# A change to a kernel

A Trainium2 kernel in Tile for eight cores. Each change is traced through the code before it is run; then its result is given, and at the end why.

## The inputs

From the reference program:

~~~python
kernel_name = 'mk_adj_resnorm_d2_adj_r2_a623fd'
_drawn_inputs = setup_float32
def setup_float32(seed: int=0):
    np.random.seed(seed)
    _w = jnp.asarray
    def _rec_inputs():
        import jax
        import jax.numpy as jnp
        _gk = jax.random.key(0)
        x = -0.000929 + 1 * jax.random.normal(jax.random.fold_in(_gk, 1), (8192, 64), jnp.float32)
        _a = jax.random.bernoulli(jax.random.fold_in(_gk, 2), 0.000488281, (8192, 8192))
        _a = jnp.logical_or(_a, jnp.swapaxes(_a, -1, -2))
        _a = jnp.logical_or(_a, jnp.eye(8192, dtype=bool))
        _af = _a.astype(jnp.float32)
        adj = _af
        return (x, adj)
    x, adj = _rec_inputs()
    def _L0_gnn_setup():
        import jax, jax.numpy as jnp
        import numpy as np
        N, D_IN, D_OUT = (8192, 64, 64)
        AVG_DEG = 32.0
        L2_EPS = 1e-12
        key = jax.random.key(0)
        kx, ka, kw, kb = jax.random.split(key, 4)
        X = jax.random.normal(kx, (N, D_IN), dtype=jnp.float32)
        adj = (jax.random.uniform(ka, (N, N)) < AVG_DEG / N).astype(jnp.float32)
        bound = 1.0 / np.sqrt(2 * D_IN)
        W = jax.random.uniform(kw, (2 * D_IN, D_OUT), dtype=jnp.float32, minval=-bound, maxval=bound)
        b = jax.random.uniform(kb, (D_OUT,), dtype=jnp.float32, minval=-bound, maxval=bound)
        return {'X': X, 'adj': adj, 'W': W, 'b': b}
    _L0_gnn_all = _L0_gnn_setup()
    _L0_gnn_in = {k: v for k, v in _L0_gnn_all.items() if k in ('W', 'b')}
    del _L0_gnn_all
    def _L1_gnn_setup():
        import jax, jax.numpy as jnp
        import numpy as np
        N = 8192
        F = 64
        O = 64
        key = jax.random.key(0)
        k1, k2, k3 = jax.random.split(key, 3)
        features = jax.random.normal(k1, (N, F), dtype=jnp.float32)
        adj = jax.random.uniform(k2, (N, N), dtype=jnp.float32)
        W = jax.random.normal(k3, (O, 2 * F), dtype=jnp.float32)
        return {'features': features, 'adj': adj, 'W': W}
    _L1_gnn_all = _L1_gnn_setup()
    _L1_gnn_in = {k: v for k, v in _L1_gnn_all.items() if k in ('W',)}
    del _L1_gnn_all
    return {'x': x, 'adj': adj, 'L0_gnn_W': _L0_gnn_in['W'], 'L0_gnn_b': _L0_gnn_in['b'], 'L1_gnn_W': _L1_gnn_in['W']}
def setup_float32(seed=0):
    import zlib
    import numpy as np
    out = dict(_drawn_inputs(seed))
    spreads = {}
    factors = {'L0_gnn_b': 2.874}
    for name, (base, spread) in spreads.items():
        noise = np.random.default_rng([zlib.crc32(name.encode()), seed]).standard_normal(out[name].shape)
        drawn = base * np.exp(spread * noise) if base else spread * noise
        out[name] = jnp.asarray(drawn.astype(out[name].dtype))
    for name, factor in factors.items():
        out[name] = (out[name] * factor).astype(out[name].dtype)
    return out
def setup_inputs():
    return {k: jnp.asarray(v).astype(jnp.bfloat16) for k, v in setup_float32(0).items()}
~~~

## The kernel

This version passes the check below.

~~~python
from concourse import mybir, masks
import concourse.bass as bass
def input_shard_spec():
    return {"adj": (("core_a", "core_b", "hbm"), None), "x": (("core_a", "core_b", "hbm"), None)}
def kernel(tc, ins, outs):
    nc = tc.nc
    bf, f32 = mybir.dt.bfloat16, mybir.dt.float32
    OP = mybir.AluOpType
    AF = mybir.ActivationFunctionType
    x, adj, W0, b0, W1 = (ins[k] for k in ("x", "adj", "L0_gnn_W", "L0_gnn_b", "L1_gnn_W"))
    out = outs[0]
    GROUPS = [list(range(8))]
    NB = 32
    adj_v = adj[:, :].rearrange("(g i rb) (a c) -> rb g a i c", g=4, i=32, rb=8, a=4)
    x_v = x[:, :].rearrange("(p r) f -> p (r f)", p=128)
    out_v = out[:, :].rearrange("(c p r) f -> p c (r f)", c=8, p=128)
    ENG = {mybir.EngineType.DVE, mybir.EngineType.PE, mybir.EngineType.Activation, mybir.EngineType.Pool}
    with (
        tc.tile_pool(name="const", bufs=1) as cp,
        tc.tile_pool(name="ld", bufs=4) as lp,
        tc.tile_pool(name="adjT", bufs=1) as ap_,
        tc.tile_pool(name="work", bufs=3) as wp,
        tc.tile_pool(name="pset", bufs=1, space=bass.MemoryType.PSUM) as pset,
        tc.tile_pool(name="pacc", bufs=2, space=bass.MemoryType.PSUM) as pacc,
        tc.tile_pool(name="pm", bufs=2, space=bass.MemoryType.PSUM) as pm,
    ):
        xo = cp.tile([128, 8, 64], bf, name="xo")
        w0s = cp.tile([64, 2, 64], bf, name="w0s")
        w1r = cp.tile([64, 128], bf, name="w1r")
        bias = cp.tile([128, 64], bf, name="bias")
        nc.sync.dma_start(out=xo[:].rearrange("p t f -> p (t f)"), in_=x_v)
        nc.scalar.dma_start(out=w0s[:], in_=W0[:, :].rearrange("(t k) n -> k t n", t=2))
        eps = cp.tile([128, 1], f32, name="eps")
        warm = cp.tile([128, 1], f32, name="warm")
        nc.vector.memset(eps[:], 1e-5)
        nc.scalar.activation(out=warm[:], in_=eps[:], func=AF.Sqrt)
        yall = [cp.tile([128, 8, 64], bf, name=f"ya{k}") for k in range(8)]
        xw = cp.tile([128, 8, 8, 65], bf, name="xw")
        og = [cp.tile([128, 8, 256], bf, name=f"og{h}") for h in range(2)]
        xwo = cp.tile([128, 8, 65], bf, name="xwo")
        z0 = cp.tile([128, 8, 64], f32, name="z0")
        d2 = cp.tile([128, 8], f32, name="d2")
        e2 = cp.tile([128, 8], f32, name="e2")
        identb = cp.tile([128, 128], bf, name="identb")
        identf = cp.tile([128, 128], f32, name="identf")
        zero = cp.tile([128, 128], bf, name="zero")
        wcen = cp.tile([64, 64], f32, name="wcen")
        w1t = cp.tile([64, 64], bf, name="w1t")
        w1c = cp.tile([64, 64], f32, name="w1c")
        ob = [cp.tile([128, 4, 64], bf, name=f"ob{h}") for h in range(2)]
        cc_cm = tc.collective(replica_groups=GROUPS, shared_outs=[y[:] for y in yall] + [xw[:], og[0][:], og[1][:]], sems=11)
        ms_cm = tc.manual_schedule(engines=ENG)
        cc = cc_cm.__enter__()
        ms_cm.__enter__()
        masks.make_identity(nc, identb[:])
        masks.make_identity(nc, identf[:])
        nc.gpsimd.memset(xwo[:, :, 64:65], 1.0)
        nc.vector.memset(zero[:], 0.0)
        xto_p = pset.tile([64, 8, 128], bf, name="xto_p", tag="s0")
        xto = cp.tile([64, 8, 128], bf, name="xto")
        for k in range(8):
            nc.tensor.transpose(out=xto_p[:, k, :], in_=xo[:, k, :], identity=identb[:])
        nc.scalar.copy(out=xto[:, 0:4, :], in_=xto_p[:, 0:4, :])
        nc.vector.tensor_copy(out=xto[:, 4:8, :], in_=xto_p[:, 4:8, :])
        zo_p = [pset.tile([128, 8, 64], f32, name=f"zo_p{t}", tag=f"s{1 + t}") for t in range(2)]
        for t in range(2):
            for k in range(8):
                nc.tensor.matmul(out=zo_p[t][:, k, :], lhsT=xto[:, k, :], rhs=w0s[:, 1 - t, :], start=True, stop=True)
        nc.scalar.copy(out=xwo[:, 0:4, 0:64], in_=zo_p[0][:, 0:4, :])
        nc.vector.tensor_copy(out=xwo[:, 4:8, 0:64], in_=zo_p[0][:, 4:8, :])
        inc = cc.remote_dma_broadcast_einops(
            xw[:].rearrange("p e k f -> p (e k f)"), xwo[:].rearrange("p k f -> p (k f)"), remote_sem=cc.sems[8],
            repeat="R (m e) f -> S (R m) (e f)", sizes={"e": 8},
        )
        cc.wait_inc(cc.sems[8], inc, acquire=[xw[:]])
        nc.scalar.dma_start(out=bias[:], in_=b0[None, :].to_broadcast([128, 64]))
        nc.scalar.dma_start(out=w1r[:], in_=W1[:, :])
        def setup2():
            nc.vector.tensor_tensor(
                out=z0[:], in0=zo_p[1][:], in1=bias[:].unsqueeze(1).to_broadcast([128, 8, 64]), op=OP.add
            )
            st, mv = cp.tile([64, 6], f32, name="wst"), cp.tile([64, 2], f32, name="wmv")
            nc.vector.bn_stats(out=st[:], in_=w1r[:, 64:128])
            nc.vector.bn_aggr(out=mv[:], in_=st[:])
            nc.vector.tensor_scalar(out=wcen[:], in0=w1r[:, 64:128], scalar1=mv[:, 0:1], scalar2=None, op0=OP.subtract)
            w1p = pm.tile([64, 64], bf, name="w1p", tag="m")
            nc.tensor.transpose(out=w1p[:], in_=w1r[:, 0:64], identity=identb[0:64, 0:64])
            w1q = pm.tile([64, 64], f32, name="w1q", tag="m")
            nc.tensor.transpose(out=w1q[:], in_=wcen[:], identity=identf[0:64, 0:64])
            nc.scalar.copy(out=w1t[:], in_=w1p[:])
            nc.scalar.copy(out=w1c[:], in_=w1q[:])
            for j in range(4):
                acc2.append(pset.tile([128, 512], f32, name=f"acc2{j}", tag=f"s{j}"))
                nc.tensor.matmul(out=acc2[j][:, 0:128], lhsT=zero[:], rhs=zero[:], start=True, stop=False, skip_group_check=True)
        acc2 = []
        def a2(rb):
            return acc2[rb // 2][:, 64 * (rb % 2):64 * (rb % 2) + 64]
        adjT = [ap_.tile([128, NB, 128], f32, name=f"aT{k}") for k in range(8)]
        aTb = [
            t[:].rearrange("p t i -> p (t i)").bitcast(bf).rearrange("p (t i two) -> p t i two", t=NB, two=2) for t in adjT
        ]
        st8 = [dict() for _ in range(8)]
        def wt(rb, name, shape, dt=f32):
            st8[rb][name] = wp.tile(shape, dt, name=name)
            return st8[rb][name]
        def load_t(rb, g):
            A = lp.tile([128, 1024], f32, name="A")
            nc.sync.dma_start(out=A[:].bitcast(bf), in_=adj_v[rb, g])
            st8[rb][g] = A
        def tr(rb, g, lo=0, hi=NB):
            nc.vector.transpose(
                out=adjT[rb][:, lo:hi, 32 * g:32 * g + 32],
                in_=st8[rb][g][:].rearrange("p (q b) -> p b q", b=NB)[:, lo:hi, :],
            )
        def l1(rb, lo=0, hi=64):
            if lo == 0:
                st8[rb]["acc"] = pacc.tile([128, 65], f32, name="acc")
                nc.tensor.matmul(out=st8[rb]["acc"][:], lhsT=identb[:], rhs=xwo[:, rb, :], start=True, stop=False)
            acc = st8[rb]["acc"]
            for r in range(lo, hi):
                nc.tensor.matmul(
                    out=acc[:], lhsT=aTb[rb][:, r // 2, :, r % 2], rhs=xw[:, r // 8, r % 8, :], start=False, stop=(r == 63)
                )
        def ln_a(rb, fast):
            acc = st8[rb]["acc"]
            d1, z, zr = wt(rb, "d1", [128, 1]), wt(rb, "z", [128, 64]), wt(rb, "zr", [128, 64])
            sq, ss, rn = wt(rb, "sq", [128, 64]), wt(rb, "ss", [128, 1]), wt(rb, "rn", [128, 1])
            nc.vector.tensor_scalar(out=d1[:], in0=acc[:, 64:65], scalar1=1.0, scalar2=None, op0=OP.max)
            nc.vector.scalar_tensor_tensor(out=z[:], in0=z0[:, rb, :], scalar=d1[:], in1=acc[:, 0:64], op0=OP.mult, op1=OP.add)
            nc.scalar.activation(out=zr[:], in_=z[:], func=AF.Relu)
            if fast:
                nc.vector.scalar_tensor_tensor(out=sq[:], in0=z[:], scalar=0.0, in1=z[:], op0=OP.max, op1=OP.mult, accum_out=ss[:])
            else:
                nc.scalar.activation(out=sq[:], in_=zr[:], func=AF.Square, accum_out=ss[:])
            nc.scalar.activation(out=rn[:], in_=ss[:], func=AF.Sqrt)
            nc.scalar.copy(out=d2[:, rb:rb + 1], in_=acc[:, 64:65])
            nc.gpsimd.tensor_scalar(out=e2[:, rb:rb + 1], in0=d2[:, rb:rb + 1], scalar1=d2[:, rb:rb + 1], scalar2=1e-5, op0=OP.mult, op1=OP.mult)
        def ln_b(rb):
            u, n, e1 = wt(rb, "u", [128, 64]), wt(rb, "n", [128, 1]), wt(rb, "e1", [128, 1])
            s = st8[rb]
            nc.vector.scalar_tensor_tensor(out=n[:], in0=s["d1"][:], scalar=1e-12, in1=s["rn"][:], op0=OP.mult, op1=OP.max)
            nc.vector.tensor_scalar(out=e1[:], in0=n[:], scalar1=n[:], scalar2=1e-5, op0=OP.mult, op1=OP.mult)
            nc.vector.scalar_tensor_tensor(out=u[:], in0=xo[:, rb, :], scalar=n[:], in1=s["zr"][:], op0=OP.mult, op1=OP.add)
        def ln_c(rb):
            s = st8[rb]
            st, rs = wt(rb, "st", [128, 6]), wt(rb, "rs", [128, 1])
            nc.vector.bn_stats(out=st[:], in_=s["u"][:].unsqueeze(2).to_broadcast([128, 64, 2]))
            nc.scalar.activation(out=rs[:], in_=st[:, 2:3], func=AF.Sqrt, scale=1.0 / 64, bias=s["e1"][:])
        def ln_d(rb):
            nc.vector.reciprocal(out=st8[rb]["rs"][:], in_=st8[rb]["rs"][:])
        def pe_t(rb):
            ut_p = pm.tile([64, 128], f32, name="ut_p", tag="m")
            nc.tensor.transpose(out=ut_p[:], in_=st8[rb]["u"][:], identity=identf[:])
            ut = wt(rb, "ut", [64, 128])
            nc.scalar.copy(out=ut[:], in_=ut_p[:])
        def pe_y(rb):
            y_p = pm.tile([128, 64], f32, name="y_p", tag="m")
            nc.tensor.matmul(out=y_p[:], lhsT=st8[rb]["ut"][:], rhs=w1c[:], start=True, stop=True)
            ymine = wt(rb, "ymine", [128, 64], bf)
            nc.scalar.activation(out=ymine[:], in_=y_p[:], func=AF.Copy, scale=st8[rb]["rs"][:])
            ya = yall[rb]
            inc = cc.remote_dma_broadcast_einops(
                ya[:].rearrange("p e f -> p (e f)"), ymine[:], remote_sem=cc.sems[rb],
                repeat="R (m e) f -> S (R m) (e f)", sizes={"e": 8},
            )
            cc.wait_inc(cc.sems[rb], inc, acquire=[ya[:]])
        def pe_s0(rb):
            s = st8[rb]
            rd, x1s = wt(rb, "rd", [128, 1]), wt(rb, "x1s", [128, 64], bf)
            nc.gpsimd.tensor_scalar(out=rd[:], in0=s["rs"][:], scalar1=d2[:, rb:rb + 1], scalar2=None, op0=OP.mult)
            nc.gpsimd.tensor_scalar(
                out=x1s[:], in0=s["u"][:], scalar1=s["st"][:, 1:2], scalar2=rd[:], op0=OP.subtract, op1=OP.mult
            )
        def pe_s1(rb):
            xst_p = pm.tile([64, 128], bf, name="xst_p", tag="m")
            nc.tensor.transpose(out=xst_p[:], in_=st8[rb]["x1s"][:], identity=identb[:])
            xst = wt(rb, "xst", [64, 128], bf)
            nc.scalar.copy(out=xst[:], in_=xst_p[:])
        def pe_s2(rb):
            xst = st8[rb]["xst"]
            nc.tensor.matmul(out=a2(rb), lhsT=xst[:], rhs=w1t[:], start=False, stop=False, skip_group_check=True)
            nc.tensor.matmul(out=a2(rb), lhsT=xst[:], rhs=identb[0:64, 0:64], start=False, stop=False, skip_group_check=True)
        def l2(k, rb):
            for e in range(8):
                r = 8 * e + k
                nc.tensor.matmul(
                    out=a2(rb), lhsT=aTb[rb][:, r // 2, :, r % 2], rhs=yall[k][:, e, :],
                    start=False, stop=(k == 7 and e == 7), skip_group_check=True,
                )
        for rb in range(8):
            for g in range(4):
                load_t(rb, g)
        def run(kq):
            for k, q in kq:
                l2(k, q)
        done = set()
        for t in range(8):
            p, pp = t - 1, t - 2
            early, was_early = p >= 3, pp >= 3
            todo = [(k, q) for k in range(pp + 1 if t >= 4 else pp) for q in range(p + 1) if (k, q) not in done]
            if t == 7:
                todo, rest = todo[:9], todo[9:] + [(k, 7) for k in range(6)]
            done.update(todo)
            if t == 1:
                setup2()
            if was_early:
                ln_d(pp)
            tr(t, 0)
            if was_early:
                pe_t(pp)
            if p >= 0:
                l1(p, 0, 20)
            if pp >= 0:
                if not was_early:
                    pe_t(pp)
                    ln_d(pp)
            if p >= 0 and not was_early:
                l1(p, 20, 40)
            if pp >= 0:
                pe_y(pp)
                pe_s0(pp)
            if p >= 0:
                l1(p, 20 if was_early else 40, 64)
            tr(t, 1)
            if pp >= 0:
                pe_s1(pp)
                run(todo[:2])
                pe_s2(pp)
            run(todo[2:])
            if p >= 0 and early:
                ln_a(p, p == 6)
            tr(t, 2)
            if p >= 0:
                if early:
                    ln_b(p)
                else:
                    ln_a(p, False)
            if t < 7:
                if early:
                    ln_c(p)
                tr(t, 3)
                if p >= 0 and not early:
                    ln_b(p)
                    ln_c(p)
        for c in range(4):
            tr(7, 3, 8 * c, 8 * c + 8)
            if c == 0:
                ln_c(6)
                pe_t(6)
            l1(7, 16 * c, 16 * c + 16)
        ln_d(6)
        pe_y(6)
        ln_a(7, True)
        run(rest[:5])
        ln_b(7)
        pe_s0(6)
        pe_t(7)
        ln_c(7)
        ln_d(7)
        run(rest[5:7])
        pe_y(7)
        pe_s0(7)
        pe_s1(6)
        run(rest[7:8])
        pe_s2(6)
        run(rest[8:])
        run([(6, q) for q in range(5)])
        pe_s1(7)
        run([(6, q) for q in range(5, 7)])
        pe_s2(7)
        run([(6, 7)])
        run([(7, q) for q in range(8)])
        n2 = [dict() for _ in range(4)]
        def stat(j):
            s = n2[j]
            s["st"] = cp.tile([128, 2, 3], f32, name=f"st2{j}")
            s["rs"] = cp.tile([128, 2], f32, name=f"rs2{j}")
            s["nb"] = cp.tile([128, 2], f32, name=f"nb2{j}")
            nc.vector.bn_stats(
                out=s["st"][:].rearrange("p h c -> p (h c)"), in_=acc2[j][:, 0:128].rearrange("p (h f) -> p f h", h=2)
            )
            for h in range(2):
                nc.scalar.activation(
                    out=s["rs"][:, h:h + 1], in_=s["st"][:, h, 2:3], func=AF.Sqrt, scale=1.0 / 64,
                    bias=e2[:, 2 * j + h:2 * j + h + 1],
                )
        def norm(j):
            s = n2[j]
            nc.vector.reciprocal(out=s["rs"][:], in_=s["rs"][:])
            if j < 3:
                nc.vector.scalar_tensor_tensor(
                    out=s["nb"][:], in0=s["st"][:, :, 1], scalar=-1.0, in1=s["rs"][:], op0=OP.mult, op1=OP.mult
                )
            for h in range(2):
                o = ob[j // 2][:, 2 * (j % 2) + h, :]
                if h == 0 or j == 3:
                    nc.vector.tensor_scalar(
                        out=o, in0=a2(2 * j + h), scalar1=s["st"][:, h, 1:2], scalar2=s["rs"][:, h:h + 1],
                        op0=OP.subtract, op1=OP.mult,
                    )
                else:
                    nc.scalar.activation(
                        out=o, in_=a2(2 * j + h), func=AF.Identity, scale=s["rs"][:, h:h + 1], bias=s["nb"][:, h:h + 1]
                    )
        def send(h):
            inc = cc.remote_dma_broadcast_einops(
                og[h][:], ob[h][:].rearrange("p a f -> p (a f)"), remote_sem=cc.sems[9 + h], repeat="R p f -> S p R f"
            )
            cc.wait_inc(cc.sems[9 + h], inc, acquire=[og[h][:]])
            nc.sync.dma_start(out=out_v[:, :, 256 * h:256 * h + 256], in_=og[h][:])
        stat(0)
        stat(1)
        norm(0)
        stat(2)
        norm(1)
        send(0)
        stat(3)
        norm(2)
        norm(3)
        send(1)
        ms_cm.__exit__(None, None, None)
        cc_cm.__exit__(None, None, None)
~~~

## The check

Each version is built for the chip and then run in the instruction-level simulator with its race detector on. The run must end, and the outputs must be finite and agree with the reference within bounds. A version can fail by a data race, a semaphore race, a deadlock, NaN or inf, wrong values, a read of memory that it has not written, or a refusal by the build. The simulator fills memory that was never written with NaN and refuses most reads of bytes that still belong to an earlier tile. Tile gives a tile its slot at its first write; tiles of one tag take their slots in the order in which the code first writes them, while other ready work may be reordered; a deadlock over slots is found when the kernel is built.

## Change 1, to the kernel above

~~~diff
--- before.py
+++ after.py
@@ -1,5 +1,6 @@
 from concourse import mybir, masks
 import concourse.bass as bass
+from concourse.libnrt import PhysicalAddress, get_dma_mask_from_physical, logical_to_physical_core_id
 def input_shard_spec():
     return {"adj": (("core_a", "core_b", "hbm"), None), "x": (("core_a", "core_b", "hbm"), None)}
 def kernel(tc, ins, outs):
@@ -303,10 +304,17 @@
                         out=o, in_=a2(2 * j + h), func=AF.Identity, scale=s["rs"][:, h:h + 1], bias=s["nb"][:, h:h + 1]
                     )
         def send(h):
-            inc = cc.remote_dma_broadcast_einops(
-                og[h][:], ob[h][:].rearrange("p a f -> p (a f)"), remote_sem=cc.sems[9 + h], repeat="R p f -> S p R f"
-            )
-            cc.wait_inc(cc.sems[9 + h], inc, acquire=[og[h][:]])
+            for arm in tc.SwitchCoreId([mybir.EngineType.Pool], n=128):
+                rank = arm.logical % 8
+                dst = logical_to_physical_core_id(arm.logical - rank)
+                to = PhysicalAddress.from_phys(dst)
+                mask = get_dma_mask_from_physical(int(arm) % 128, dst)
+                cc.remote_dma(
+                    og[h][:, rank, :], ob[h][:].rearrange("p a f -> p (a f)"), remote_sem=cc.sems[9 + h],
+                    pid=to.pnc, routing_id=to.rid, dma_engine_mask=mask,
+                )
+                if rank == 0:
+                    cc.wait_inc(cc.sems[9 + h], 8 * bin(mask).count("1"), acquire=[og[h][:]])
             nc.sync.dma_start(out=out_v[:, :, 256 * h:256 * h + 256], in_=og[h][:])
         stat(0)
         stat(1)
~~~

### Trace

1. The diff, in order.
 - The import hunk adds `PhysicalAddress`, `get_dma_mask_from_physical` and `logical_to_physical_core_id`. It touches no buffer.
 - The `send` hunk removes `remote_dma_broadcast_einops` from `ob[h]` to `og[h]` and the wait on `cc.sems[9 + h]` for the returned `inc`.
 - It adds a switch over the core id on Pool with 128 arms. Each arm has one `cc.remote_dma` into `og[h][:, rank, :]`, addressed to `arm.logical - rank`.
 - It adds a `wait_inc` for `8 * bin(mask).count("1")`, traced only in arms with `rank == 0`.
 - `nc.sync.dma_start(out=out_v..., in_=og[h][:])` is unchanged and stays outside the switch.

2. Names and shapes. `og[h]` is `[128, 8, 256]` bf16, so `og[h][:, rank, :]` is `[128, 256]`. `ob[h]` is `[128, 4, 64]`, rearranged to `[128, 256]`. Both hold 512 bytes per partition, in the same dtype. `rank` is a Python number from 0 to 7, because `arm.logical % 8` is taken per arm, so the last slice is elements 1792:2048 of 2048. This closes in bounds.

3. Operands. The transfer is SBUF to SBUF with no cast. The partition comes from dim 0 on both sides, and the row slice is 256 contiguous elements. Nothing touches PSUM, so Pool may issue it. No new tile or tag is allocated.

4. Does `ob[h]` hold complete data at each send? `norm(0)` writes `ob[0][:, 0, :]` and `[:, 1, :]`. `norm(1)` writes `[:, 2, :]` and `[:, 3, :]`, and `send(0)` follows in code. `norm(2)` and `norm(3)` fill `ob[1]` before `send(1)`. The source access covers all four slots, so Tile sees the dependency from the VectorE and ScalarE writers. This closes.

5. Destination, by hand.
 - Core 0: `rank` = 0, `dst` is the physical id of logical 0, and the target is its own `og[h][:, 0, :]`.
 - Core 3: `rank` = 3, the logical target is 3 - 3 = 0, slice `[:, 3, :]`.
 - Core 7: `rank` = 7, the logical target is 7 - 7 = 0, slice `[:, 7, :]`.
 
 Eight disjoint slices therefore land on logical core 0. Together they cover all 2048 elements per partition there, and the order matches `(c p r)` with c = 8. Core 0's layout is right.

6. Semaphore values on core 0. The passing code took `inc` from the helper, while here the count is computed. If a mask has m bits, the wait is 8m. Eight senders reach exactly 8m provided each sender's mask towards core 0 also has m bits. The mask is computed per sender from `int(arm) % 128` and `dst`, and `get_dma_mask_from_physical` is not printed, so equality across senders cannot be read from the lines. The verdict does not rest on it.

7. Could `sems[9]` and `sems[10]` be confused? `send(0)` uses sem 9 and `send(1)` uses sem 10. `sems=11` gives indices 0 to 10. Sems 0 to 7 serve `ya` and 8 serves `xw`. No wait counts another transfer's increments, so this closes.

8. Does the output DMA on core 0 wait for data? The wait has `acquire=[og[h][:]]`, and the sync DMA reads the same `og[h][:]`. The acquire covers the whole tile, so the DMA is ordered behind the wait in core 0's arm. The Trainium skill's DMA page says only the full increment means all data landed, and 8m is that full count when the masks agree. Core 0 closes on that condition.

9. Is there a crossing with a transpose on the crossbar? The only transposes are `nc.vector.transpose` and `nc.tensor.transpose`, and no DMA transposes are issued. The remote-write hang condition needs crossbar transposes, so this closes.

10. Who writes `og[h]` on core 3?
 - The passing code broadcast from all eight cores to all eight cores, so each core's `og[h]` received eight slices.
 - After the change every `remote_dma` has `dst` equal to the group's rank 0.
 - Core 3's own arm writes `og[h][:, 3, :]` on core 0. Cores 0, 1, 2, 4, 5, 6 and 7 also write to core 0.
 - There is no memset or local copy into `og`. The only other mentions are its allocation, its listing in `shared_outs`, the `acquire` of the wait and the read by the output DMA.
 
 No byte of core 3's `og[0]` or `og[1]` is ever written.

11. Does core 3 still read it? `nc.sync.dma_start(out=out_v[:, :, 256 * h:256 * h + 256], in_=og[h][:])` is outside the arm and outside `if rank == 0`, so it runs on all eight cores. On core 3 it reads 128 partitions × 2048 bf16 elements and stores them to `out`. The same holds for cores 1, 2, 4, 5, 6 and 7. The removed wait was those cores' only gate on `og[h]`, and the removed broadcast was their only source.

12. Could those cores' outputs be irrelevant? `input_shard_spec` names only `adj` and `x`, and nothing in the kernel marks `out` as belonging to core 0. `out_v` spans all eight c blocks on each core, so each core is written as the producer of a full output. Even if only core 0's copy were compared, the read of unwritten SBUF on seven cores would remain, and the check lists that as a failure in itself.

13. Could it hang instead? Non-zero cores have no wait on sems 9 or 10 and receive no increments there. Core 0 receives eight senders' increments, and none of those senders waits on core 0 at this stage. No cycle appears.

14. Ranking. Certain on every schedule is the read of never-written `og[h]` on seven cores, first met at the output DMA of `send(0)`. With the NaN fill, the same bytes hold NaN on those cores. Only possible is a mask-count mismatch on core 0. The remaining doubt is whether the check looks at anything beyond core 0. The forecast is a failure by a read of unwritten memory.

Verdict before the run: it reads memory that it has not written, or goes out of bounds (chance of passing: 30 in 100).

### Result

The version read memory that it had not written, or went out of bounds.

~~~text
concourse.bass_interp.WorkerFailure: Worker process crashed during simulation: 2 (exit code 1), 3 (exit code 1), 4 (exit code 1), 5 (exit code 1), 7 (exit code 1)
Worker 2 raised RuntimeError: Attempt to read data for sbuf tensor og0_134 (id: 21) accessed memory that's uninitialized
(The other workers' errors are in this exception's `raised`, and on stderr.)
~~~

## Why change 1 failed

Another version passed the same check. Against the failing version:

~~~diff
--- before.py
+++ after.py
@@ -49,12 +49,14 @@
         w1t = cp.tile([64, 64], bf, name="w1t")
         w1c = cp.tile([64, 64], f32, name="w1c")
         ob = [cp.tile([128, 4, 64], bf, name=f"ob{h}") for h in range(2)]
-        cc_cm = tc.collective(replica_groups=GROUPS, shared_outs=[y[:] for y in yall] + [xw[:], og[0][:], og[1][:]], sems=11)
         ms_cm = tc.manual_schedule(engines=ENG)
-        cc = cc_cm.__enter__()
         ms_cm.__enter__()
         masks.make_identity(nc, identb[:])
         masks.make_identity(nc, identf[:])
+        for h in range(2):
+            nc.vector.memset(og[h][:], 0.0)
+        cc_cm = tc.collective(replica_groups=GROUPS, shared_outs=[y[:] for y in yall] + [xw[:], og[0][:], og[1][:]], sems=11)
+        cc = cc_cm.__enter__()
         nc.gpsimd.memset(xwo[:, :, 64:65], 1.0)
         nc.vector.memset(zero[:], 0.0)
         xto_p = pset.tile([64, 8, 128], bf, name="xto_p", tag="s0")
@@ -314,7 +316,11 @@
                     pid=to.pnc, routing_id=to.rid, dma_engine_mask=mask,
                 )
                 if rank == 0:
-                    cc.wait_inc(cc.sems[9 + h], 8 * bin(mask).count("1"), acquire=[og[h][:]])
+                    total = sum(
+                        bin(get_dma_mask_from_physical(logical_to_physical_core_id(arm.logical + r), dst)).count("1")
+                        for r in range(8)
+                    )
+                    cc.wait_inc(cc.sems[9 + h], total, acquire=[og[h][:]])
             nc.sync.dma_start(out=out_v[:, :, 256 * h:256 * h + 256], in_=og[h][:])
         stat(0)
         stat(1)
@@ -326,5 +332,5 @@
         norm(2)
         norm(3)
         send(1)
+        cc_cm.__exit__(None, None, None)
         ms_cm.__exit__(None, None, None)
-        cc_cm.__exit__(None, None, None)
~~~

Each arm pushes `ob[h]` into `og[h][:, rank, :]` on `arm.logical - rank`, so all eight slices land on core 0. No line fills `og[h]` on cores 1 to 7. Yet `nc.sync.dma_start(out=out_v..., in_=og[h][:])` stands after the switch and runs on every core.

By the tools' settled behaviour, `cc.wait_inc` as called here only announces a count. A reader after the join waits for the largest count over the arms, and the join pads the other arms up to it. Cores 1 to 7 therefore get past that wait with no data delivered and read `og0`. The message names it for worker 2; workers 2, 3, 4, 5 and 7 crashed. The replaced broadcast filled all eight slices on every core.

The rule that decides is the check's refusal to read unwritten memory.

The repair's `nc.vector.memset(og[h][:], 0.0)` makes the bytes written. It stands before `cc_cm.__enter__()`, likely so that no peer's push meets it. It silences the read and does not cure it: cores 1 to 7 now store zeros, and the pass suggests, likely, that only core 0's `out` is compared. On a chip those cores would store stale bytes in their own `out`, and core 0 would be untouched by this fault, so likely only the checker objects (not run).

The trace in hindsight. Steps 10 and 11 decided it, with the right cause.

Step 13 is false: "Non-zero cores have no wait on sems 9 or 10". Their output DMA after the join carries the largest count, and padding meets it.

Step 11's "The removed wait was those cores' only gate" is true of the passing code, but it misleads where it suggests that no gate is left: in the changed code the announced count, padded at the join, still gates their output DMA.

Step 8 is false in "ordered behind the wait in core 0's arm": the arm executes no wait, and the DMA waits after the join.

Step 6 left the mask counts to unprinted code. The passing version sums all eight senders' masks in `total`, so it lacks that possible fault; whether the counts differed is not run. Step 12's doubt is settled: the unwritten read fails by itself.

To carry over. When a broadcast becomes a push to one core under a core-id switch, check every read of the destination after the join on the cores that receive nothing, since padding lets their wait pass without data.
